# A change to a kernel

A Trainium2 kernel in Tile. Each change is traced through the code before it is run; then its result is given, and at the end why.

## The kernel

This version passes the check below. Parts that the changes do not touch are left out, as marked.

~~~python
from contextlib import ExitStack
import numpy as np
import concourse.bass as bass
import concourse.tile as tile
from concourse import mybir
from concourse.ap import dram_disjoint_views
from concourse.masks import make_identity
F32 = mybir.dt.float32
BF16 = mybir.dt.bfloat16
I32 = mybir.dt.int32
AF = mybir.ActivationFunctionType
ALU = mybir.AluOpType
# ... lines 13 to 15 left out
P = 128
C = 256
HW = 64
N = HW * HW
NT = N // P
NB = 512
NBLK = N // NB
TPB = NB // P
NH = 8
D = C // NH
NE = 8
PT = 9
GP = NH * PT
PADW = HW + 2
HH = HW // 2
HROWS = HH + 2
VW = HW + 4
WINS = (64, 32, 16)
TR, TCOL = 8, 16
HC = TCOL // 2
NU = HW // HC
# ... lines 37 to 39 left out
MT = 2 * P
# ... lines 41 to 54 left out
PR = {}
# ... lines 56 to 65 left out
def bc(ap, axis, n):
    ap = ap.unsqueeze(axis)
    shape = list(ap.shape)
    shape[axis] = n
    return ap.to_broadcast(shape)
class Net:
# ... lines 72 to 75 left out
    def constants(self, pool):
# ... lines 77 to 88 left out
        nc.gpsimd.affine_select(out=self.grp, in_=self.grp, pattern=[[-8, 16], [0, 8]], base=0,
                                channel_multiplier=1, compare_op=ALU.is_ge, fill=0.0)
        nc.gpsimd.affine_select(out=self.grp, in_=self.grp, pattern=[[8, 16], [0, 8]], base=7,
# ... lines 92 to 94 left out
    def weights(self, pool, names):
        for i, name in enumerate(names):
# ... lines 97 to 101 left out
    def rows(self, pool, first, last):
        lo, hi = PR[first].start, PR[last].stop
        pr = pool.tile([P, hi - lo], F32, tag=f"pr_{first}", name="pr", bufs=1)
        self.nc.scalar.dma_start(out=pr, in_=self.A["pr"][lo:hi].partition_broadcast(P))
        for name, at in PR.items():
            if lo <= at.start and at.stop <= hi:
                self.r[name] = pr[:, at.start - lo : at.stop - lo]
    def par(self, name, i=0, n=1):
        at = PP[name].start + i
# ... lines 111 to 113 left out
    def mm(self, out, pairs):
        for i, (lhsT, rhs) in enumerate(pairs):
            self.nc.tensor.matmul(out, lhsT, rhs, start=(i == 0), stop=(i == len(pairs) - 1))
    def rstd(self, pool, var, eps, tag):
# ... lines 118 to 121 left out
        nc.vector.reciprocal(r, r)
        return r
    def group_norm(self, x, dst):
        nc, tc = self.nc, self.tc
        with tc.tile_pool(name="gn", bufs=1) as pool:
# ... lines 127 to 135 left out
            for a, b in zip(dst(0), dst(1)):
                nc.vector.tensor_scalar(*a, mean[:, 0:1], r[:, 0:1], ALU.subtract, ALU.mult)
# ... lines 138 to 153 left out
    def layer_norm(self, pool, x, out, eps, on_act=False):
        nc = self.nc
        to = lambda i: out[i] if isinstance(out, list) else out[:, i, :]
# ... lines 157 to 165 left out
        nc.vector.reciprocal(r, r)
# ... lines 167 to 169 left out
        for i in range(n):
            if on_act:
                nc.scalar.activation(to(i), x[:, i, :], AF.Identity, bias=shift[:, i : i + 1], scale=r[:, i : i + 1])
            else:
                nc.vector.tensor_scalar(to(i), x[:, i, :], mv[:, i, 0:1], r[:, i : i + 1], ALU.subtract, ALU.mult)
        return r, (shift if on_act else None)
    def to_channels(self, ps_pool, tag, src, dst, *more, on_act=False):
        nc = self.nc
        for k in range(2):
            ps = ps_pool.tile([P, NB], F32, tag=tag, name="tr_ps")
            for i in range(TPB):
                for z, a in enumerate((src,) + more):
                    nc.tensor.matmul(ps[:, i * P : (i + 1) * P], a[:, i, k * P : (k + 1) * P], self.ident, is_transpose=True,
                                     start=(i == 0 and z == 0), stop=(i == TPB - 1 and z == len(more)))
            if k == 0 or on_act:
                nc.scalar.copy(dst[:, k, :], ps)
            else:
                nc.vector.tensor_copy(dst[:, k, :], ps)
    def consts0(self, pool):
        nc = self.nc
        self.head_at = pool.tile([P, NBLK, 4 * NBLK], F32, tag="head_at", name="head_at")
        nc.gpsimd.memset(self.head_at, 0.0)
# ... lines 192 to 198 stand in the diff
        nc = self.nc
        it_i = tmp.tile([P, 1], I32, tag="it_i", name="m_it")
        nc.gpsimd.iota(it_i, pattern=[[0, 1]], base=0, channel_multiplier=1)
        h_i = tmp.tile([P, 1], I32, tag="h_i", name="m_hi")
        nc.vector.tensor_scalar(h_i, it_i, 6, 3, ALU.logical_shift_right, ALU.logical_shift_left)
        c_i = tmp.tile([P, 1], I32, tag="c_i", name="m_ci")
        nc.vector.tensor_single_scalar(c_i, it_i, HC - 1, ALU.bitwise_and)
        w_i = tmp.tile([P, 1], I32, tag="w_i", name="m_wi")
        nc.vector.tensor_tensor(w_i, c_i, h_i, ALU.bitwise_or)
        r_i = tmp.tile([P, 1], I32, tag="r_i", name="m_ri")
        nc.vector.tensor_scalar(r_i, it_i, 3, TR - 1, ALU.logical_shift_right, ALU.bitwise_and)
        t_i = tmp.tile([P, 1], I32, tag="t_i", name="m_ti")
        nc.vector.tensor_single_scalar(t_i, it_i, 3, ALU.logical_shift_right)
        q_i = tmp.tile([P, TCOL], I32, tag="q_i", name="m_qi")
        nc.gpsimd.iota(q_i, pattern=[[1, TCOL]], base=0, channel_multiplier=0)
        qf = tmp.tile([P, TCOL], F32, tag="qf", name="m_q")
        nc.vector.tensor_copy(qf, q_i)
        def ahead(k_i, n):
            kf = tmp.tile([P, 1], F32, tag="kf", name="m_k")
# ... lines 218 to 221 left out
        d_row, d_col, d_tall, d_half = ahead(r_i, TR), ahead(w_i, TCOL), ahead(t_i, TR), ahead(c_i, HC)
        def inside(out, d, at, ws):
            lo, hi = float(-(ws // 2) - at), float(ws // 2 - 1 - at)
            nc.vector.tensor_single_scalar(out, d, lo, ALU.is_ge)
            nc.vector.scalar_tensor_tensor(out, d, hi, out, ALU.is_le, ALU.mult)
        M = {}
        for ws, nr, n in ((32, 2, 10), (16, 1, 14)):
            rows = tmp.tile([P, 3, TR], F32, tag="rows", name="m_rows")
            cols = tmp.tile([P, 5, TCOL], F32, tag="cols", name="m_cols")
            for i, di in enumerate((-nr, 0, nr)):
                inside(rows[:, i], d_row, TR * di, ws)
            for j in range(5):
                inside(cols[:, j], d_col, TCOL * (1 - j % 3), ws)
            halves = cols.rearrange("p j (h c) -> p (j h) c", c=HC)
            full = pool.tile([P, 3, n, TR, HC], BF16, tag=f"mask{ws}", name=f"mask{ws}")
            for to, of, m in ((0, 0, 10),) if ws == 32 else ((2, 1, 4), (8, 1, 3), (11, 2, 3)):
                for i in range(3):
                    nc.gpsimd.tensor_tensor(full[:, i, to : to + m], bc(bc(rows[:, i], 1, m), 3, HC), bc(halves[:, of : of + m], 2, TR), ALU.mult)
            M[ws] = full.rearrange("p i j r c -> p i j (r c)")
        for to, of in ((0, 0), (6, 4)):
            nc.gpsimd.tensor_copy(M[16][:, :, to : to + 2], bc(M[32][:, 1, of : of + 2], 1, 3))
        rows = tmp.tile([P, 10, TR], F32, tag="rows10", name="m_rows")
        for i in range(10):
            inside(rows[:, i], d_tall, -TR * (i - 4), 64)
        cols = tmp.tile([P, 2, HC], F32, tag="cols2", name="m_cols")
        for s, du in enumerate((-4, 4)):
            inside(cols[:, s], d_half, HC * du, 64)
        full = pool.tile([P, 2, 10, TR, HC], BF16, tag="mask_c", name="mask_c")
        for s in range(2):
            nc.gpsimd.tensor_tensor(full[:, s], bc(rows, 3, HC), bc(bc(cols[:, s], 1, TR), 1, 10), ALU.mult)
        M["c"] = full.rearrange("p s i r c -> p s i (r c)")
        rows = tmp.tile([P, 2, TR], F32, tag="rows2", name="m_rows")
        for s, di in enumerate((-4, 4)):
            inside(rows[:, s], d_row, TR * di, 64)
        hf = tmp.tile([P, 1], F32, tag="hf", name="m_h")
        nc.vector.tensor_copy(hf, h_i)
        near = tmp.tile([P, 10], F32, tag="near", name="m_near")
        nc.vector.memset(near, 1.0)
        nc.vector.tensor_scalar(near[:, 0:2], hf.to_broadcast([P, 2]), 0.0, None, ALU.is_equal)
        nc.vector.tensor_scalar(near[:, 8:10], hf.to_broadcast([P, 2]), 0.0, None, ALU.is_gt)
        full = pool.tile([P, 2, 10, TR, HC], BF16, tag="mask_r", name="mask_r")
        for s in range(2):
            nc.gpsimd.tensor_tensor(full[:, s], bc(bc(rows[:, s], 1, 10), 3, HC), bc(bc(near, 2, TR), 3, HC), ALU.mult)
        M["r"] = full.rearrange("p s i r c -> p s i (r c)")
        return M
    def layer0(self, xc, x, xd, done):
        nc, tc = self.nc, self.tc
        mom = self.mom
        with tc.tile_pool(name="l0", bufs=1) as pool, tc.tile_pool(name="l0d", bufs=1, space=DRAM) as dpool:
            q = [pool.tile([P, N], F32, tag=f"q{hf}", name=f"l0_q{hf}") for hf in range(2)]
            k = [pool.tile([P, N], F32, tag=f"k{hf}", name=f"l0_k{hf}") for hf in range(2)]
            v = pool.tile([P, NT, P], F32, tag="v", name="l0_v")
            dram = lambda nm, shape: [dpool.tile(shape, F32, tag=f"{nm}{hf}", name=f"l0_{nm}{hf}") for hf in range(2)]
            vd, fard, neard = dram("vd", [NT, P, P]), dram("fard", [P, NBLK, NU, D]), dram("neard", [P, NBLK, 4, D])
            od = dram("od", [P, NBLK, NU, P // 2])
            recd = dpool.tile([2, 3 * D, NB], F32, tag="recd", name="l0_recd")
            with tc.tile_pool(name="l0m", bufs=1) as tmp:
                M = self.masks0(pool, tmp)
            with tc.tile_pool(name="l0y", bufs=1) as ypool:
                self.consts0(ypool)
                y = ypool.tile([P, 2, N], F32, tag="y", name="l0_y")
                tiled = lambda a: a.rearrange("p (i u r c) -> p i r u c", i=NBLK, u=NU, r=TR)
                raster = lambda a: a.rearrange("p (i r u c) -> p i r u c", i=NBLK, r=TR, u=NU)
                self.group_norm(xc, lambda m: [(tiled(y[:, m])[:, i], raster(xc[:, m])[:, i]) for i in range(NBLK)])
                done()
                with (
                    tc.tile_pool(name="l0g", bufs=1) as gpool,
                    tc.tile_pool(name="l0a", bufs=2) as wp,
# ... lines 290 to 300 stand in the diff
                tc.tile_pool(name="l0_ps", bufs=1, space=PSUM) as ps,
            ):
# ... lines 303 to 317 stand in the diff
                self.later, self.second = [], []
                with tc.manual_schedule(engines={mybir.EngineType.PE}):
                    for hf in range(2):
                        go = [None, lambda: nc.sync.dma_start(out=v, in_=vd[1].rearrange("t p c -> p t c"))][hf]
                        done = [lambda: tall(1), lambda: None][hf]
                        self.half0(hf, q[hf], k[hf], v, vt, fard[hf], neard[hf], od[hf], recd[hf], M, bd, x, xd, st, wp, ps, go, done)
                    for go in self.second:
                        go()
                    while self.later:
                        self.later.pop(0)()
# ... lines 328 to 348 stand in the diff
                for j in range(2):
                    t = nb * TPB + i + j
                    self.mm(p[:, j].rearrange("p a c -> p (a c)"),
                            [(y[:, kt, t * P : (t + 1) * P], w["w_kv0"][:, kt, cols]) for kt in range(2)])
                nc.scalar.activation(kt4[:, i : i + 2, :], p[:, :, 0, :], AF.Sigmoid)
                ps_v.append(p[:, :, 1, :].rearrange("p t (h c) -> p t h c", c=D))
                nc.scalar.activation(sq[:, i : i + 2], ps_v[-1], AF.Square)
# ... lines 356 to 381 stand in the diff
            add(ends, first(a, 0, 1), first(a, 1, 1))
            two = out[:, 1:7:5]
            add(two, first(a, 2, 1), first(a, 3, 1))
            add(ends, ends, two)
            for i in range(1, 4):
                add(out[:, i], out[:, i - 1], a[:, i + 3])
                add(out[:, 7 - i], out[:, 8 - i], a[:, 4 - i])
        add(pairs, S[:, :, 0::2], S[:, :, 1::2])
        add(near[:, :7], pairs[:, :7], pairs[:, 1:])
        add(near[:, 7], pairs[:, 7], pairs[:, 6])
        add(near[:, 1:7], near[:, 1:7], pairs[:, :6])
        nc.sync.dma_start(out=neard, in_=near)
        seven(R, S)
# ... lines 395 to 441 stand in the diff
        def states(wi, n, src):
            b = bd[wi][n % 2]
            for h in range(4):
                hp = slice(h * D, (h + 1) * D)
                nc.sync.dma_start(out=b[hp, :, hp], in_=src[hp])
            return b
        q4 = q.rearrange("p (i u n) -> p i u n", i=NBLK, u=NU)
        k4 = k.rearrange("p (i u n) -> p i u n", i=NBLK, u=NU)
        wide = lambda i, j, qs, n: (lambda hp: k[hp, (4 * i + j) * P : (4 * i + j + 1) * P], lambda hp: v[:, 4 * i + j, hp], qs, n)
        rcp = {}
        def norms(I, wis):
            for wi in wis:
                b = wp.tile([P, NB], F32, tag="rcp", name="l0_rcp")
                at = wi * D + 4 * I
                nc.sync.dma_start(out=b, in_=bc(recd[at : at + 4, :], 1, D))
                rcp.setdefault(I, {})[wi] = b
        for u in range(NU):
            s, uk = (1, u + 4) if u < 4 else (0, u - 4)
            b = states(0, u, fard[:, :, u, :])
            kt = wp.tile([P, NBLK, HB], F32, tag="kc", name="l0_kc")
            nc.sync.dma_start(out=kt, in_=k4[:, :, uk, :])
            kt = kt.rearrange("p i n -> p (i n)")
            jobs = []
            for ik in range(4):
                i0, i1 = max(0, 2 * ik - 4), min(NBLK - 1, 2 * ik + 5)
                n = i1 - i0 + 1
                piece = (lambda hp, ik=ik, kt=kt: kt[hp, ik * P : (ik + 1) * P], lambda hp, ik=ik, uk=uk: vt[:, ik, uk, hp],
                         q4[:, i0 : i1 + 1, u, :], n)
                mask = M["c"][:, s, i0 - 2 * ik + 4 : i1 - 2 * ik + 5, :]
                jobs.append(([piece], self.plain(HB, mask), [("a", HB, 0, n, i0, 1, 0, 1)]))
            def keep(accs, u=u):
                o = wp.tile([P, NBLK, HB], F32, tag="far", name="l0_o64")
                nc.scalar.copy(o.rearrange("p i n -> p (i n)"), accs["a"])
                nc.sync.dma_start(out=od[:, :, u, :], in_=o)
            self.region0({"a": (HB, [(b[:, i, :], q4[:, i, u, :], i) for i in range(NBLK)])}, jobs, wp, ps, keep, go if u == 0 else None)
        for I in range(NBLK):
            rows_of = lambda part, got={}, I=I: lambda accs: self.out_rows(hf, I, accs, got.get("o"), rcp[I], x, xd, st, wp, ps, part)
            norms(I, (0,))
            got = {}
            def cols_of(got=got, I=I):
                got["o"] = wp.tile([P, NU, HB], F32, tag="far", name="l0_far")
                nc.sync.dma_start(out=got["o"], in_=od[:, I])
            di, s = (4, 1) if I < 4 else (-4, 0)
            at = lambda j, u0, n: wide(I + di, j, q4[:, I, u0 : u0 + n, :], n)
            jobs = []
            for pieces, mask in (
                ([(3, 4, 4), (0, 0, 4)], bc(M["r"][:, s, 4, :], 1, NU)),
                ([(1, 0, 7), (0, 4, 1)], M["r"][:, s, 2:10, :]),
                ([(3, 3, 1), (2, 1, 7)], M["r"][:, s, 0:8, :]),
            ):
                jobs.append(([at(*p) for p in pieces], self.plain(HB, mask),
                             [("a", HB, z, n, u0, 1, sum(p[2] for p in pieces[:z]), 1) for z, (_, u0, n) in enumerate(pieces)]))
            self.region0({"a": (HB, [])}, jobs, wp, ps, rows_of(0, got), cols_of)
            if I == 0:
                done()
            norms(I, (1, 2))
            b = states(1, I, neard[:, I])
            jobs = []
            for di in (-2, 2, -1, 0, 1):
                if not 0 <= I + di < NBLK:
                    continue
                at = lambda j, t0, n: wide(I + di, j, q4[:, I, 2 * t0 : 2 * (t0 + n), :], 2 * n)
                edge = M[32][:, 1 + di // 2 if abs(di) == 2 else 1]
                both = M[16][:, 1 + di] if abs(di) < 2 else None
                if abs(di) == 2:
                    jobs.append(([at(0, 0, 2), at(3, 2, 2)], self.plain(P, edge[:, 2:10]), [("b", P, 0, 2, 0, 1, 0, 1), ("b", P, 1, 2, 2, 1, 2, 1)]))
                    for j in (1, 2):
                        jobs.append(([at(j, j - 1, 3)], self.plain(P, edge[:, 0:6]), [("b", P, 0, 3, j - 1, 1, 0, 1)]))
                else:
                    ends = self.halves(edge, P)[:, 0:3:2]
                    jobs.append(([at(3, 2, 2), at(0, 0, 2)],
                                 [("v", P, slice(0, 4, 3), ends, slice(0, 2)), ("v", HB, slice(1, 7), both[:, 8:14], slice(4, 10)),
                                  ("v3", P, slice(0, 4, 3), ends, slice(0, 2)),
                                  ("g2", P, slice(0, 4, 3), ends, slice(0, 2)), ("g", HB, slice(1, 7), both[:, 8:14], slice(4, 10))],
                                 [("b", P, 0, 1, 2, 1, 0, 1), ("b", P, 1, 1, 1, 1, 1, 1), ("c", HB, 0, 3, 5, 1, 4, 1), ("c", HB, 1, 3, 0, 1, 7, 1)]))
                    for j in (1, 2):
                        jobs.append(([at(j, j - 1, 3)],
                                     [("v", None, None, both[:, 0:8], slice(0, 2)), ("v3", P, slice(0, 3, 2), ends, slice(0, 4, 3)),
                                      ("g2", None, None, both[:, 0:8], slice(0, 2)), ("g3", HB, slice(1, 5), both[:, 2:6], slice(2, 6))],
# ... lines 521 to 531 left out
    def plain(self, kind, mask):
        n = mask.shape[1] * (P // 2) // kind
        mask = self.halves(mask, kind)
        return [("v", kind, slice(0, n), mask, slice(0, n)), ("g", kind, slice(0, n), mask, slice(0, n))]
    def region0(self, full, jobs, wp, ps, after, before=None):
        nc = self.nc
        HB = P // 2
        accs, seen = {}, {nm: {f[2] for f in fs} for nm, (_, fs) in full.items()}
        left = {nm: sum(o[0] == nm for job in jobs for o in job[2]) for nm in full}
        heads = [(pair, j, slice((2 * pair + j) * D, (2 * pair + j + 1) * D)) for j in range(2) for pair in range(2)]
        def first(i):
            pieces, parts, _ = jobs[i]
            n = sum(p[3] for p in pieces)
            s = {}
            for z, (key, _, qs, m) in enumerate(pieces):
                at = sum(p[3] for p in pieces[:z])
                for pair, j, hp in heads:
                    if z == 0:
                        s[pair, j] = ps.tile([P, NU, HB], F32, tag="s", name="l0_s", bufs=6)[:, :n, :]
                    nc.tensor.matmul(s[pair, j][:, at : at + m, :], key(hp), qs[hp], start=(z == 0), stop=(z == len(pieces) - 1))
# ... lines 552 to 554 left out
            to = lambda pair, j, kind, at: self.halves(sms[pair][:, j, :8] if kind is None else sms[pair][:, j], kind)[:, at]
# ... lines 556 to 572 left out
        def second(i, sms):
            pieces, _, subs = jobs[i]
# ... lines 575 to 582 left out
            for nm, wide, z, t, at, step, of, skip in subs:
                left[nm] -= 1
                to = [at + step * y for y in range(t)]
# ... lines 586 to 606 left out
    def out_rows(self, hf, I, accs, o64, rcp, x, xd, st, wp, ps, part):
# ... lines 608 to 616 left out
        cols = slice(I * NB, (I + 1) * NB)
# ... lines 618 to 626 left out
        def project(m):
            def go():
                p = ps.tile([P, NB], F32, tag="cx", name="l0_x_ps")
                self.mm(p, [(w["w_out0"][:, wi * 2 + hf, m * P : (m + 1) * P], o[:, wi, :]) for wi in range(3)])
                pv = p.rearrange("p (u r c) -> p u r c", u=NU, r=TR)
                xv = xs[:, m, :].rearrange("p (r u c) -> p u r c", r=TR, u=NU)
                nc.vector.tensor_add(xv, xv, pv)
                if hf == 1:
                    nc.vector.bn_stats(st[m][:, I, :], xs[:, m, :])
                if m == 1:
                    nc.sync.dma_start(out=xd.rearrange("m p n -> p m n")[:, :, cols], in_=xs)
# ... lines 638 to 648 left out
    def layer1(self, t, xd):
        nc, tc = self.nc, self.tc
        with tc.tile_pool(name="l1", bufs=1) as pool:
# ... lines 652 to 656 left out
            with tc.tile_pool(name="l1g", bufs=3) as gpool:
                mean, r = self.group_scale(gpool, self.mom)
                nc.vector.tensor_sub(mean, mean, self.par("bout0", 0, 2))
                for i in range(NBLK):
# ... lines 661 to 663 left out
                    for h in range(2):
                        lo, hi = max(TR * i, 0 if h == 0 else HH - 1), min(TR * i + TR, HH + 1 if h == 0 else HW)
# ... lines 666 to 672 left out
            with (
                tc.tile_pool(name="l1v", bufs=1) as vpool,
                tc.tile_pool(name="l1d", bufs=1, space=DRAM) as dpool,
# ... lines 676 to 679 left out
    def layer1_near(self, y, t, xd, pool, dpool, wp, ps):
        nc, w = self.nc, self.w
        bn_s, bn_t = self.bn(pool)
        vt = dpool.tile([VW, VW, C], F32, tag="vt", name="vt")
        zero = pool.tile([P, 2 * C], F32, tag="zero", name="zero")
        nc.gpsimd.memset(zero, 0.0)
        for at in (0, VW - 2):
# ... lines 687 to 689 left out
        def values(b):
            vs = wp.tile([P, TPB, C], F32, tag="vs", name="l1_v", bufs=2)
            for i in range(0, TPB, 2):
                p = ps.tile([P, 2, C], F32, tag="acc", name="l1_v_ps", bufs=2)
                for j in range(2):
                    r = b * TPB + i + j
                    for kt in range(2):
                        for h in range(2):
                            nc.tensor.matmul(p[h * HW : (h + 1) * HW, j, :], y[:, kt, h, r + 1, 1 : HW + 1],
                                             w["w_in1"][:, kt, :], start=(kt == 0), stop=(kt == 1))
                nc.vector.tensor_add(vs[:, i : i + 2, :], p, bc(self.row("b_in"), 1, 2))
            for h in range(2):
                r0 = HH * h + b * TPB + 2
                nc.sync.dma_start(out=vt[2 : HW + 2, r0 : r0 + TPB, :], in_=vs[h * HW : (h + 1) * HW])
# ... lines 704 to 714 left out
        with self.tc.manual_schedule(engines={mybir.EngineType.PE}):
# ... lines 716 to 752 left out
    def near_offsets(self, b, y, wp, ps):
        nc, w = self.nc, self.w
        R = TPB
# ... lines 756 to 773 left out
        def norm():
# ... lines 775 to 778 left out
            for i in range(2):
                n.append(wp.tile([P, 2, C], F32, tag="n", name="l1_n"))
# ... lines 781 to 783 left out
        def turn(i):
            fT.append(wp.tile([P, 2, 2, P], F32, tag="fT", name="fT"))
# ... lines 786 to 799 left out
    def near_weights(self, b, om, spare, wp):
        nc = self.nc
        R, K3 = TPB, 3 * NH
# ... lines 803 to 838 left out
        def rows(dy):
            ts = [term(dy - ky, ky) for ky in range(3) if 0 <= dy - ky < 3]
# ... lines 841 to 849 left out
    def near_products(self, b, xd, t, wg, vks, chunk, bn_s, bn_t, wp, ps):
        nc, w = self.nc, self.w
        R = TPB
        sx = wp.tile([P, 2, 2, R, HW], F32, tag="sx", name="l1_sx")
        held = {}
# ... lines 855 to 864 left out
        def unit(r, dy):
# ... lines 866 to 874 left out
            if dy == 4:
                pr = held["pr4"]
            else:
                pr = wp.tile([P, 5, NH, D], F32, tag="pr", name="l1_pr", bufs=3)
# ... lines 879 to 906 left out
    def layer1_any(self, xc, t):
        nc, tc, w = self.nc, self.tc, self.w
        with (
            tc.tile_pool(name="l1a", bufs=1) as pool,
            tc.tile_pool(name="l1ad", bufs=1, space=DRAM) as dpool,
        ):
# ... lines 913 to 922 left out
            ):
# ... lines 924 to 928 left out
                for i in range(NPOS // P):
                    pt = tpool.tile([P, NH, 4, D], F32, tag="pt", name="pt")
                    for dy in range(2):
                        ps = ps_t.tile([P, 2, C], F32, tag="ps", name="pt_ps")
# ... lines 933 to 938 left out
                        dst = pt[:, :, 2 * dy : 2 * dy + 2, :]
# ... lines 940 to 949 left out
    def deform(self, xc, ypad, table, pool):
# ... lines 951 to 962 left out
        base = pool.tile([P, 2, T4, GP], F32, tag="base", name="base")
# ... lines 964 to 969 left out
        with (
            tc.tile_pool(name="l1aw", bufs=1) as wp,
            tc.tile_pool(name="l1ag", bufs=2) as gpool,
            tc.tile_pool(name="l1a_ps", bufs=2, space=PSUM) as ps,
        ):
            for b in range(NBLK):
# ... lines 976 to 999 left out
                near = wp.tile([P, 2, T4, GP], I32, tag="near", name="near")
# ... lines 1001 to 1009 left out
                at = wp.tile([P, T4, GP], F32, tag="at", name="at")
# ... lines 1011 to 1024 left out
                right = wp.tile([P, T4, GP], F32, tag="right", name="right")
# ... lines 1026 to 1074 left out
    def attn2(self, t, S):
        nc, tc = self.nc, self.tc
        with tc.tile_pool(name="a2", bufs=1) as pool:
            A = {}
            A["qk"] = pool.tile([P, NT, 2 * C], F32, tag="qk", name="a2_qk")
# ... lines 1080 to 1093 left out
            ):
                self.rows(wp, "b_qkv2", "b_qkv2")
                stages = [self.attn2_project(b, t, A, wg_bd, wp, ps) for b in range(NBLK)]
                go = lambda b, *names: [stages[b][nm]() for nm in names if 0 <= b < NBLK]
# ... lines 1098 to 1125 left out
    def kv_blocks(self, pool, kv_bd, wg_bd):
# ... lines 1127 to 1135 left out
        for h in range(4):
            hp = slice(h * D, (h + 1) * D)
# ... lines 1138 to 1147 left out
    def attn2_project(self, b, t, A, wg_bd, wp, ps):
        nc, w = self.nc, self.w
        tiles = slice(b * TPB, (b + 1) * TPB)
        pairs = slice(2 * b, 2 * b + 2)
        heads = lambda x: x.rearrange("p t (h d) -> p t h d", d=D)
        of = lambda nm: A[nm].rearrange("p a s h -> p s a h")[:, pairs]
        by_tile = lambda x: x.rearrange("p (s a) h -> p s a h", a=2)
        q, k, v = A["qk"][:, tiles, 0:C], A["qk"][:, tiles, C:], A["v"][:, tiles, :]
        vT = A["vT"][:, :, b * NB : (b + 1) * NB]
        room = lambda: wp.tile([P, TPB, C], F32, tag="room", name="a2_room", bufs=3)
        held = {}
# ... lines 1159 to 1170 left out
        def lengths():
            ss = wp.tile([P, 2, TPB, NH], F32, tag="ss", name="a2_ss")
# ... lines 1173 to 1203 left out
            nc.scalar.copy(of("gate"), by_tile(g))
# ... lines 1205 to 1209 left out
    def attn2_fac(self, A):
        nc, tc = self.nc, self.tc
        NS, L = NT // 2, 2 * P
# ... lines 1213 to 1215 left out
        ):
# ... lines 1217 to 1222 left out
            rows = ps.tile([P, 2, 2, P], F32, tag="rows", name="a2_rows")
# ... lines 1224 to 1229 left out
            def carry(ends, scan, first):
                R = pool.tile([P, len(ends), NS], F32, tag="R", name="a2_R")
# ... lines 1232 to 1285 left out
    def attn2_sum(self, t, A, ked, wp, ps, route):
        nc, w = self.nc, self.w
        tri = self.triangle(wp)
        qTs, sms, before, cTs = {}, {}, {}, {}
        two = lambda u: slice(2 * u, 2 * u + 2)
        keys = lambda ti: A["qk"][:, ti, C:]
# ... lines 1292 to 1299 left out
                    nc.tensor.transpose(p[:, m, j, :], A["qk"][:, 2 * u + j, m * P : (m + 1) * P], self.ident)
            qTs[u] = wp.tile([P, 2, 2, P], F32, tag="qT", name="a2_qT")
            nc.scalar.copy(qTs[u], p)
        def scores(u):
            sms[u] = []
            for pair in range(2):
                s = ps.tile([P, 2, 2, 2, P], F32, tag="s", name="a2_s", bufs=2)
                for m in range(2):
                    for j in range(2):
                        for i in range(2):
                            hp = slice((2 * pair + i) * D, (2 * pair + i + 1) * D)
# ... lines 1311 to 1322 left out
                before[ti + 1] = wp.tile([P, 2, P], F32, tag="before", name="a2_before", bufs=4)
# ... lines 1324 to 1327 left out
        def context(u):
            c = ps.tile([P, 2, 2, P], F32, tag="c", name="a2_c_ps")
            def earlier(j, first):
                for m in range(2):
                    for h in range(4):
                        hp = slice(h * D, (h + 1) * D)
                        nc.tensor.matmul(c[hp, m, j, :], before[2 * u + j][hp, m, hp], qTs[u][hp, m, j, :], start=(first and m == 0), stop=False)
            def within(j, first):
                for m in range(2):
                    for h in range(4):
                        hp = slice(h * D, (h + 1) * D)
# ... lines 1339 to 1362 left out
        with self.tc.manual_schedule(engines={mybir.EngineType.PE}):
# ... lines 1364 to 1386 left out
    def attn2_any(self, t):
        nc, tc, w = self.nc, self.tc, self.w
        with tc.tile_pool(name="a2", bufs=1) as pool:
            ctxt = pool.tile([P, NT, C], F32, tag="ctxt", name="ctxt")
            sim = pool.tile([P, NT, NH], F32, tag="sim", name="sim")
            gate = pool.tile([P, NT, NH], F32, tag="gate", name="gate")
# ... lines 1393 to 1398 left out
            ):
                for b in range(NBLK):
                    tiles = slice(b * TPB, (b + 1) * TPB)
# ... lines 1402 to 1411 left out
    def attn2_chunks(self, t, ctxt, sim, gate):
# ... lines 1413 to 1418 left out
        ):
# ... lines 1420 to 1427 left out
            for b in range(NBLK):
                tiles = slice(b * TPB, (b + 1) * TPB)
# ... lines 1430 to 1448 left out
                ss = wp.tile([P, TPB, 2 * NH], F32, tag="ss", name="a2_ss")
# ... lines 1450 to 1472 left out
                    before = wp.tile([P, 2, P], F32, tag="before", name="a2_before")
# ... lines 1474 to 1497 left out
    def attn2_scans(self, sim, gate, fac):
# ... lines 1499 to 1502 left out
        ):
            rows = []
# ... lines 1505 to 1542 left out
        self.before = pool.tile([P, P], F32, tag="before", name="before")
# ... lines 1544 to 1557 left out
        self.base = pool.tile([P, NE], F32, tag="base", name="base")
# ... lines 1559 to 1564 left out
    def top2(self, pool, lg, hot, w, e1):
        nc = self.nc
        T = lg.shape[1]
# ... lines 1568 to 1595 left out
        tiles = slice(t0, t0 + T)
        small = lambda p: p[:, : T * NE].rearrange("p (i e) -> p i e", e=NE)
        flat = lambda a: a.rearrange("p i e -> p (i e)")
# ... lines 1599 to 1637 left out
        at = room("f_at")[:, :T]
# ... lines 1639 to 1643 left out
        nc.vector.tensor_copy(S["to"][:, :, tiles], place)
# ... lines 1645 to 1681 left out
        rows = tl([NE], "rows")
# ... lines 1683 to 1813 left out
        tiles = list(tiles)
        nc.scalar.activation(wp.tile([P, 1], F32, tag="g", name="f_gelu", bufs=1), self.one, AF.Gelu)
        ld = {i: load(i) for i in tiles[:ahead]}
        xT = turn(ld[tiles[0]][0])
        to = where(tiles[0], ld[tiles[0]][0])
# ... lines 1819 to 1868 left out
    def attn3(self, t, S):
# ... lines 1870 to 1872 left out
        with (
            tc.tile_pool(name="a3", bufs=1) as pool,
            tc.tile_pool(name="a3d", bufs=1, space=DRAM) as dpool,
        ):
# ... lines 1877 to 1899 left out
            ):
# ... lines 1901 to 1908 left out
                def add(b):
                    y = room()[:, : 2 * TPB * C].rearrange("p (r i c) -> p r i c", r=2, c=C)
                    self.outputs(b, y)
                    part = t[:, b * TPB : (b + 1) * TPB, :]
                    for r in range(2):
                        nc.vector.tensor_tensor(part, part, y[:, r], ALU.add)
# ... lines 1915 to 1980 left out
                    kt = wp.tile([P, 8, P], F32, tag="kt", name="a3_kt", bufs=4)
# ... lines 1982 to 1996 left out
                def scores(g):
# ... lines 1998 to 2001 left out
                    A = {i: kt[:, z, :] for i, z in zip(range(1, 8), (1, 3, 7, 2, 4, 5, 6))}
# ... lines 2003 to 2026 left out
                def values(g):
                    b, j = divmod(g, NPAIR)
                    if j == 0:
                        acc[b] = [ps.tile([P, 2, QB], F32, tag=f"o{z}", name=f"a3_o{z}_ps") for z in "abcd"]
                    ra, rb, rc, rd = acc[b]
                    e, et = es.pop(g)
                    for out, i, right, side in (
                        (ra[:, 0], 2, e[:, 0], 0), (ra[:, 1], 3, et[:, 2], 1), (rd[:, 0], 0, e[:, 3], 2), (rb[:, 0], 4, et[:, 0], 0),
                        (rb[:, 1], 5, et[:, 1], 1), (rc[:, 0], 6, e[:, 2], 0), (rc[:, 1], 1, et[:, 3], 1),
                    ):
                        nc.tensor.matmul(out, vs[:, j, i, :], right, start=(j == 0 and side != 1), stop=(j == NPAIR - 1 and side != 0))
                    if j == NPAIR - 1:
                        oT = oTs[b] = wp.tile([P, 2, 2, QB], F32, tag="oT", name="a3_oT", bufs=1)
                        flat = oT.rearrange("p m h n -> p (m h) n")
                        u1, u2 = small("u1"), small("u2")
                        nc.scalar.copy(u1, ra[:, 0])
                        nc.vector.tensor_tensor(u2, u1, ra[:, 1], ALU.add)
                        together(u1, u2, rd[:, 0], rb, rc, flat[:, 0], flat[:, 1:3], flat[:, 3])
# ... lines 2045 to 2197 left out
    def run(self, x, out):
        tc, nc = self.tc, self.nc
        with tc.tile_pool(name="const", bufs=1) as cpool, ExitStack() as left:
# ... lines 2201 to 2208 left out
            dpool = left.enter_context(tc.tile_pool(name="imgd", bufs=1, space=DRAM))
# ... lines 2210 to 2279 left out
    cols = lambda a: a.reshape(-1, P).T
    w_om = cat([i["L1_conv_w_off"], i["L1_conv_w_mask"]], 1)
    b_om = cat([i["L1_conv_b_off"], i["L1_conv_b_mask"]])
    at = np.arange(2 * GP).reshape(NH, PT, 2).transpose(2, 1, 0).reshape(-1)
# ... lines 2284 to 2320 left out
    pr = {
        "ln_g": i["L1_conv_ln_g"], "ln_b": i["L1_conv_ln_b"],
        "b_om": b_om, "b_omp": b_om[by_point],
        "b_qkv2": cat([i["L2_attn_wq_b"], i["L2_attn_wk_b"], i["L2_attn_wv_b"]]),
        "qk_scale": i["L2_attn_qk_norm_scale"].reshape(-1), "wg_b": i["L2_attn_wg_b"],
        "bv3": i["L3_attn_bv"], "bg3": i["L3_ffn_bg"], "b_in": i["L1_conv_b_in"], "wo_b": i["L2_attn_wo_b"],
# ... lines 2327 to 2329 left out
def kernel(**inputs):
# ... lines 2331 to 2335 left out
    A = {}
    feed = {}
    for name, a in arrays.items():
        A[name] = nc.dram_tensor(f"in_{name}", a.shape, mybir.dt.from_np(a.dtype), kind="ExternalInput").ap()
# ... lines 2340 to 2345 left out
~~~

## The check

Each version is built for the chip and then run in the instruction-level simulator with its race detector on. The run must end, and the outputs must be finite and agree with the reference within bounds. A version can fail by a data race, a semaphore race, a deadlock, NaN or inf, wrong values, a read of memory that it has not written, or a refusal by the build. The simulator fills memory that was never written with NaN and refuses most reads of bytes that still belong to an earlier tile. Tile gives a tile its slot at its first write; tiles of one tag take their slots in the order in which the code first writes them, while other ready work may be reordered; a deadlock over slots is found when the kernel is built. The race detector takes semaphore waits and drains, with what follows from them, as order. Queue order serves between TensorE's matmuls and transposes, except in the row-tile case below; on another engine it does not order a compute instruction's write after an earlier compute instruction's read, whatever the distance. It also counts as data races, when nothing orders them, two engines on one PSUM bank and 32-partition quadrant, reads included; two matmuls from different row tiles of one tiling mode into one bank and quadrant; and two Pool instructions in which different Q7 cores both read or both write the same 16 partitions, the cores being counted from each operand's start partition. A wait on an engine's compute instruction covers its earlier compute instructions. Most reads of SBUF or PSUM bytes last written under another tensor's name are refused, padding included.

## Change 1, to the kernel above

~~~diff
--- before.py
+++ after.py
@@ -192,7 +192,7 @@
         for h in range(4):
             flat = self.head_at[h * D : (h + 1) * D].rearrange("p a b -> p (a b)")
             nc.gpsimd.memset(flat[:, h : h + 36 * (NBLK - 1) + 1 : 36], 1.0)
-        self.gate = pool.tile([P, TR, HW], F32, tag="gate", name="gate")
+        self.gate = pool.tile([P, TR, HW + 1], F32, tag="gate", name="gate")
         nc.gpsimd.memset(self.gate, 1.0)
         nc.gpsimd.memset(self.gate[:, :, 0:1], 0.0)
     def masks0(self, pool, tmp):
@@ -290,11 +290,14 @@
                     tc.tile_pool(name="l0a_ps", bufs=2, space=PSUM) as ps,
                 ):
                     self.weights(ypool, ["w_qk0", "w_kv0"])
-                    for hf in range(2):
-                        S = gpool.tile([P, NBLK, NU, D], F32, tag="S", name="l0_S")
-                        self.project0(hf, y, q[hf], k[hf], None if hf else v, vd[hf], S, wp, ps)
-                        self.sums0(S, fard[hf], neard[hf], gpool)
-                        self.norms0(q[hf], k[hf], recd[hf], gpool, wp, ps)
+                    T = gpool.tile([P, HW + 1, HW + 1], F32, tag="T", name="l0_T")
+                    nc.gpsimd.memset(T[:, 0, :], 0.0)
+                    nc.gpsimd.memset(T[:, 1:, 0:1], 0.0)
+                    ET = mybir.EngineType
+                    with tc.manual_schedule(engines={ET.PE, ET.DVE, ET.Activation, ET.Pool}):
+                        for hf in range(2):
+                            S = gpool.tile([P, NBLK, NU, D], F32, tag=f"S{hf}", name="l0_S")
+                            self.prep0(hf, y, q[hf], k[hf], None if hf else v, vd[hf], S, fard[hf], neard[hf], recd[hf], T, gpool, wp, ps)
             with (
                 tc.tile_pool(name="l0o", bufs=1) as wop,
                 tc.tile_pool(name="l0w", bufs=2) as wp,
@@ -303,15 +306,14 @@
                 vt = wop.tile([P, 4, NU, P], F32, tag="vt", name="l0_vt")
                 def tall(hf):
                     by_rows = vd[hf].rearrange("(i b j) (h n) c -> b n i j h c", b=2, j=4, h=2)
-                    for b in range(2):
-                        for i in range(4):
-                            (nc.sync, nc.scalar)[b].dma_start(
-                                out=vt[b * HW : (b + 1) * HW, i].rearrange("p (j h) c -> p j h c", h=2), in_=by_rows[b][:, i])
+                    for u in (4, 5, 6, 7, 0, 1, 2, 3):
+                        for b in range(2):
+                            (nc.sync, nc.scalar)[b].dma_start(out=vt[b * HW : (b + 1) * HW, :, u], in_=by_rows[b][:, :, u // 2, u % 2])
                 tall(0)
                 self.weights(wop, ["w_out0"])
                 bd = [[wp.tile([P, (NU, 4)[wi], P], F32, tag=f"bd{wi}{i}", name=f"l0_bd{wi}", bufs=1) for i in range(2)] for wi in range(2)]
                 for b in bd[0] + bd[1]:
-                    nc.gpsimd.memset(b, 0.0)
+                    (nc.vector if b is bd[0][0] else nc.gpsimd).memset(b, 0.0)
                 self.zero = wop.tile([P, CX], I32, tag="zero", name="zero")
                 nc.gpsimd.memset(self.zero, 0)
                 st = [pool.tile([P, NBLK, 6], F32, tag=f"st{m}", name="l0_st") for m in range(2)]
@@ -328,21 +330,32 @@
                 for m in range(2):
                     nc.vector.bn_aggr(mom[:, m, :], st[m])
                     nc.vector.tensor_add(mom[:, m, 0:1], mom[:, m, 0:1], self.par("bout0", m))
-    def project0(self, hf, y, q, k, v, vd, S, wp, ps):
+    def prep0(self, hf, y, q, k, v, vd, S, fard, neard, recd, T, pool, wp, ps):
         nc, w = self.nc, self.w
-        for dst, base in ((k, C), (q, 0)):
+        blk = lambda nb: slice(nb * NB, (nb + 1) * NB)
+        def channels(dst, nb, base, also=None):
+            p = ps.tile([P, NB], F32, tag="qk", name="l0_qk_ps", bufs=3)
             cols = slice(base + hf * P, base + hf * P + P)
-            for nb in range(NBLK):
-                p = ps.tile([P, NB], F32, tag="qk", name="l0_qk_ps", bufs=3)
-                self.mm(p, [(w["w_qk0"][:, kt, cols], y[:, kt, nb * NB : (nb + 1) * NB]) for kt in range(2)])
-                nc.scalar.activation(dst[:, nb * NB : (nb + 1) * NB], p, AF.Sigmoid)
-        cols = slice(hf * 2 * P, (hf + 1) * 2 * P)
-        for nb in range(NBLK):
-            ts = slice(nb * TPB, (nb + 1) * TPB)
-            vb = wp.tile([P, TPB, P], F32, tag="vb", name="l0_vb") if v is None else v[:, ts, :]
+            self.mm(p, [(w["w_qk0"][:, kt, cols], y[:, kt, blk(nb)]) for kt in range(2)])
+            if also is not None:
+                nc.scalar.activation(also, p.rearrange("p (u r c) -> p r u c", u=NU, r=TR), AF.Sigmoid)
+            nc.scalar.activation(dst[:, blk(nb)], p, AF.Sigmoid)
+        q5 = q.rearrange("p (i u r c) -> p i r u c", i=NBLK, u=NU, r=TR)
+        rows = T[:, 1:].rearrange("p (i r) x -> p i r x", r=TR)
+        add = lambda o, a: nc.vector.tensor_tensor(o, o, a, ALU.add)
+        for i in range(NBLK):
+            channels(k, i, C, rows[:, i, :, 1:].rearrange("p r (u c) -> p r u c", c=HC))
+            at = rows[:, i].rearrange("p r x -> p (r x)")
+            nc.vector.tensor_tensor_scan(at, self.gate.rearrange("p r x -> p (r x)"), at, 0.0, ALU.mult, ALU.add)
+        for r in range(1, TR):
+            add(rows[:, :, r], rows[:, :, r - 1])
+        for i in range(1, NBLK):
+            add(rows[:, i], bc(rows[:, i - 1, TR - 1], 1, TR))
+        def keys(nb):
             kt4 = wp.tile([P, TPB, P], F32, tag="kt", name="l0_kt")
             ss = wp.tile([P, TPB, 4], F32, tag="ss", name="l0_ss")
             sq = wp.tile([P, TPB, 4, D], F32, tag="sq", name="l0_sq")
+            cols = slice(hf * 2 * P, (hf + 1) * 2 * P)
             ps_v = []
             for i in range(0, TPB, 2):
                 p = ps.tile([P, 2, 2, P], F32, tag="kv", name="l0_kv_ps", bufs=4)
@@ -356,26 +369,76 @@
             nc.vector.tensor_reduce(ss, sq, AX.X, ALU.add)
             nc.vector.tensor_scalar_max(ss, ss, 1e-24)
             nc.scalar.activation(ss, ss, AF.Sqrt)
+            return kt4, ss, ps_v
+        def values(nb, kt4, ss, ps_v):
+            ts = slice(nb * TPB, (nb + 1) * TPB)
+            vb = wp.tile([P, TPB, P], F32, tag="vb", name="l0_vb") if v is None else v[:, ts, :]
             nc.vector.reciprocal(ss, ss)
             for i, p in zip(range(0, TPB, 2), ps_v):
                 vs = vb[:, i : i + 2, :].rearrange("p t (h c) -> p t h c", c=D)
                 nc.vector.tensor_mul(vs, p, bc(ss[:, i : i + 2], 3, D))
             nc.sync.dma_start(out=vd[ts].rearrange("t p c -> p t c"), in_=vb)
-            sums = [ps.tile([P, TPB, P], F32, tag="qk", name="l0_S_ps", bufs=3) for _ in range(2)]
+            return kt4, vb
+        def tiles(nb, kt4, vb):
+            sums = [ps.tile([P, TPB, D], F32, tag="qk", name="l0_S_ps", bufs=3) for _ in range(2)]
             for i in range(TPB):
-                for b, p in enumerate(sums):
-                    half = slice(b * HW, (b + 1) * HW)
-                    self.mm(p[:, i, :], [(kt4[half, i, :], vb[half, i, :])])
+                for h in range(4):
+                    for b, p in enumerate(sums):
+                        half, hp = slice(b * HW, (b + 1) * HW), slice(h * D, (h + 1) * D)
+                        self.mm(p[hp, i, :], [(kt4[half, i, hp], vb[half, i, hp])])
             for b, p in enumerate(sums):
-                for h in range(4):
-                    hp = slice(h * D, (h + 1) * D)
-                    nc.scalar.copy(S[hp, nb, b::2, :], p[hp, :, hp])
+                nc.scalar.copy(S[:, nb, b::2, :], p)
+        def boxes(i):
+            found = []
+            for ws in WINS:
+                half, ni = ws // 2, ws // 2 // TR
+                d = T[:, TR * (i + ni) : TR * (i + ni + 1)] if i + ni < NBLK else bc(T[:, HW], 1, TR)
+                if i >= ni:
+                    hi, d = d, wp.tile([P, TR, HW + 1], F32, tag="d", name="l0_d")
+                    (nc.vector if ws == 16 else nc.gpsimd).tensor_tensor(d, hi, T[:, TR * (i - ni) : TR * (i - ni + 1)], ALU.subtract)
+                e = wp.tile([P, TR, HW - HC], F32, tag="e", name="l0_e")[:, :, : HW - half]
+                mid = HW - 2 * half
+                if mid > 0:
+                    nc.vector.tensor_tensor(e[:, :, :mid], d[:, :, 2 * half : HW], d[:, :, :mid], ALU.subtract)
+                nc.vector.tensor_tensor(e[:, :, mid:], bc(d[:, :, HW], 2, half), d[:, :, mid : mid + half], ALU.subtract)
+                found.append((ni, d[:, :, half : 2 * half], e))
+            return found
+        def weighed(i, found):
+            prs = []
+            wide = lambda a: a.rearrange("p r (u c) -> p r u c", c=HC)
+            for ni, left, right in found:
+                pr = wp.tile([P, NU, TR, HC], F32, tag="prq", name="l0_prq", bufs=3)
+                to = pr.rearrange("p u r c -> p r u c")
+                nc.vector.tensor_tensor(to[:, :, :ni], wide(left), q5[:, i, :, :ni], ALU.mult)
+                nc.vector.tensor_tensor(to[:, :, ni:], wide(right), q5[:, i, :, ni:], ALU.mult)
+                prs.append(pr.rearrange("p u r c -> p (u r c)"))
+            return prs
+        nrm = ps.tile([P, NB], F32, tag="nrm", name="l0_nrm_ps", bufs=1)
+        def norms(i, prs):
+            for wi, pr in enumerate(prs):
+                nc.tensor.matmul(nrm[wi * D : (wi + 1) * D, :], self.head_at[:, i, :], pr, start=(i == 0), stop=(i == NBLK - 1))
+        behind = []
+        for nb in range(NBLK):
+            channels(q, nb, 0)
+            got = keys(nb)
+            found = boxes(nb)
+            for go in behind:
+                go()
+            prs = weighed(nb, found)
+            vals = values(nb, *got)
+            behind = [lambda nb=nb, vals=vals: tiles(nb, *vals), lambda nb=nb, prs=prs: norms(nb, prs)]
+        for go in behind:
+            go()
+        rec = pool.tile([3 * D, NB], F32, tag="rec", name="l0_rec")
+        nc.vector.tensor_scalar_add(rec, nrm[: 3 * D], 1e-6)
+        nc.vector.reciprocal(rec, rec)
+        nc.sync.dma_start(out=recd, in_=rec)
+        self.sums0(S, fard, neard, pool)
     def sums0(self, S, fard, neard, pool):
         nc = self.nc
         add = lambda o, a, b: nc.gpsimd.tensor_tensor(o, a, b, ALU.add)
-        pairs = pool.tile([P, NBLK, 4, D], F32, tag="pairs", name="l0_pairs")
-        near = pool.tile([P, NBLK, 4, D], F32, tag="near", name="l0_near")
         R = pool.tile([P, NBLK, NU, D], F32, tag="R", name="l0_R")
+        pairs, near = R[:, :, :4], R[:, :, 4:]
         def seven(out, a):
             first = lambda x, i, z: x[:, i : i + 5 : 4] if z else x[:, i]
             ends = out[:, 0:8:7]
@@ -395,47 +458,6 @@
         cols = lambda x: x.rearrange("p i u e -> p u i e")
         seven(cols(S), cols(R))
         nc.sync.dma_start(out=fard, in_=S)
-    def norms0(self, q, k, recd, pool, wp, ps):
-        nc = self.nc
-        T = pool.tile([P, HW + 1, HW], F32, tag="T", name="l0_T")
-        nc.gpsimd.memset(T[:, 0, :], 0.0)
-        k5 = k.rearrange("p (i u r c) -> p i r u c", i=NBLK, u=NU, r=TR)
-        flat = lambda a: a.rearrange("p r x -> p (r x)")
-        rows = T[:, 1:].rearrange("p (i r) x -> p i r x", r=TR)
-        for i in range(NBLK):
-            nc.scalar.copy(rows[:, i].rearrange("p r (u c) -> p r u c", c=HC), k5[:, i])
-            nc.vector.tensor_tensor_scan(flat(rows[:, i]), flat(self.gate), flat(rows[:, i]), 0.0, ALU.mult, ALU.add)
-        add = lambda o, a: nc.vector.tensor_tensor(o, o, a, ALU.add)
-        for r in range(1, TR):
-            add(rows[:, :, r], rows[:, :, r - 1])
-        for i in range(1, NBLK):
-            add(rows[:, i], bc(rows[:, i - 1, TR - 1], 1, TR))
-        p = ps.tile([P, NB], F32, tag="nrm", name="l0_nrm_ps", bufs=1)
-        for i in range(NBLK):
-            prs = []
-            for ws in WINS:
-                half, ni = ws // 2, ws // 2 // TR
-                a, b = half + 1, HW - half + 1
-                d = T[:, TR * (i + ni) : TR * (i + ni + 1)] if i + ni < NBLK else bc(T[:, HW], 1, TR)
-                if i >= ni:
-                    hi, d = d, wp.tile([P, TR, HW], F32, tag="d", name="l0_d", bufs=1)
-                    nc.vector.tensor_tensor(d, hi, T[:, TR * (i - ni) : TR * (i - ni + 1)], ALU.subtract)
-                e = wp.tile([P, TR, HW], F32, tag="e", name="l0_e")
-                nc.scalar.copy(e[:, :, :a], d[:, :, half - 1 : half - 1 + a])
-                if b > a:
-                    nc.vector.tensor_tensor(e[:, :, a:b], d[:, :, a + half - 1 : b + half - 1], d[:, :, a - half - 1 : b - half - 1], ALU.subtract)
-                at = max(a, b)
-                nc.vector.tensor_tensor(e[:, :, at:], bc(d[:, :, HW - 1], 2, HW - at), d[:, :, at - half - 1 : HW - half - 1], ALU.subtract)
-                pr = wp.tile([P, NU, TR, HC], F32, tag="prq", name="l0_prq", bufs=3)
-                nc.vector.tensor_tensor(pr.rearrange("p u r c -> p r u c"), e.rearrange("p r (u c) -> p r u c", c=HC),
-                                        q[:, i * NB : (i + 1) * NB].rearrange("p (u r c) -> p r u c", u=NU, r=TR), ALU.mult)
-                prs.append(pr.rearrange("p u r c -> p (u r c)"))
-            for wi, pr in enumerate(prs):
-                nc.tensor.matmul(p[wi * D : (wi + 1) * D, :], self.head_at[:, i, :], pr, start=(i == 0), stop=(i == NBLK - 1))
-        rec = pool.tile([3 * D, NB], F32, tag="rec", name="l0_rec")
-        nc.vector.tensor_scalar_add(rec, p[: 3 * D], 1e-6)
-        nc.vector.reciprocal(rec, rec)
-        nc.sync.dma_start(out=recd, in_=rec)
     def half0(self, hf, q, k, v, vt, fard, neard, od, recd, M, bd, x, xd, st, wp, ps, go, done):
         nc, w = self.nc, self.w
         HB = P // 2
~~~

### Trace

1. Hunks in the diff's order.
 - `consts0`: gate grows from [P, 8, 64] to [P, 8, 65].
 - `layer0` preparation: one T [P, 65, 65] shared by both halves, two Pool memsets of it, `manual_schedule` over PE, DVE, Activation and Pool, and S under tags S0 and S1.
 - `tall`: sixteen DMAs split by u and b. The memset of `bd[0][0]` moves to the Vector engine.
 - `project0` becomes `prep0`: `channels` with an extra sigmoid into T, the scan over 65 columns, `keys`, `values`, `tiles` with [P, 4, 32] sums, `boxes`, `weighed`, `norms`. Tags are qk (3), kv (4), nrm (1), kt, ss, sq, vb, d, e at the pool's default, and prq (3).
 - `sums0`: pairs and near become the two halves of R. `norms0` is removed.

2. T and the scan. `nc.gpsimd.memset(T[:, 0, :], 0.0)` and `nc.gpsimd.memset(T[:, 1:, 0:1], 0.0)` write row 0 and column 0. `channels(k, i, C, rows[:, i, :, 1:]...)` writes columns 1 to 64. Every byte is written under T's name before the scan reads it. Gate is 0 in column 0 and T is 0 there, so the state restarts at each row: 0 * state + 0 = 0. Column 0 stays 0 through the row additions, so half 1 finds it valid. The two flat operands both have 8 * 65 = 520 elements.

3. PSUM space. qk has 3 banks, kv 4, nrm 1, which makes 8. A sums tile holds 4 * 32 * 4 = 512 bytes and takes one padded bank. All eight are used and none is exceeded.

4. Do the tiled matmuls in `tiles` collide? `self.mm(p[hp, i, :], [(kt4[half, i, hp], vb[half, i, hp])])` has K = 64 from partition 0 or 64, and M = 32 at one quadrant. Row half b writes only `sums[b]`, its own bank, so within one call of `tiles` two row tiles do not share a bank. Each product is a one-matmul group that overwrites its own 32 columns; its start flag clears bits, not data. The copy to `S[:, nb, b::2, :]` takes 4 by 32 from 4 by 32. No bank conflict here.

5. nrm. For nb = 0 the three matmuls start in quadrants 0, 1 and 2; for 1 to 7 they accumulate. The other matmuls issued in between use other banks, so the bits persist. `nrm[: 3 * D]` reads 96 written partitions. Half 1's first write can follow the read of half 0, which stands earlier in the order.

6. Slots of the delayed work, order fixed by `manual_schedule`. kt(0) is written in `keys(0)` and read in `tiles(0)` during trip 1, after kt(1) has been written; two are live. kt(2) is written in trip 2, after `tiles(0)`. vb in half 1 goes the same way: vb(1) is written while vb(0) has already been read by `tiles(0)`. prq: trip 0 writes three, `norms(0)` reads them in trip 1 before `weighed(1)` writes three more. kv: two per trip, freed by `values` in the same trip. These all close with their buffer counts.

7. Does the same hold for e? The pool is `tc.tile_pool(name="l0a", bufs=2) as wp`. The line is `e = wp.tile([P, TR, HW - HC], F32, tag="e", name="l0_e")` with no `bufs`, so there are two slots. `boxes(0)` runs `for ws in WINS`, that is 64, 32, 16.
 - ws = 64: half 32, mid 0. e0 is first written by the Vector subtraction of `d[:, :, mid : mid + half]`. Slot 0.
 - ws = 32: half 16, mid 32. e1 is written. Slot 1.
 - ws = 16: half 8, mid 48. e2's first write needs a slot.
 e0 sits in `found`, and its reader is `nc.vector.tensor_tensor(to[:, :, ni:], wide(right), q5[:, i, :, ni:], ALU.mult)` in `weighed`. That is called only after `found = boxes(nb)` has returned, hence after e2's writes.

8. Could the scheduler pull e0's reader forward? Both e2's writes and that reader are `nc.vector` instructions, and the Vector engine is listed in `engines={ET.PE, ET.DVE, ET.Activation, ET.Pool}`, which keeps its written order. e2's write waits for e0's release, e0's release waits for the multiply, and the multiply stands behind e2's write. That cycle exists in the first trip of half 0, whatever the timing. The removed `norms0` consumed e inside the `ws` loop, so there two slots were enough.

9. d has the same fault later. `if i >= ni` with ni = 4, 2, 1 gives no d at i = 0, one at i = 1, two at i = 2 and 3, three at i = 4. `d[:, :, half : 2 * half]` is kept in `found` as `left`, so the third d at i = 4 waits for the first d's reader in `weighed(4)`, which comes after the Vector subtraction that needs the third d. This is a second cycle, met after that of e.

10. Arithmetic of `boxes`. For a column c below half the value is d[c + half], given by `left`. For c = half + x with x < mid it is d[2 * half + x] - d[x]. Beyond that it is d[64] - d[x]. Widths are 32, 48, 56, within 56, and ni * 8 equals half for each window. The values would be right.

11. `sums0`. near is R[:, :, 4:], sent out by DMA before `seven(R, S)` overwrites R. The tile's tracked accesses make Pool wait for that DMA. pairs and near do not overlap. That aliasing is sound.

12. `tall` writes all of vt: 8 values of u times 2 halves, each with 4 values of i. The Vector memset of `bd[0][0]` is a legal SBUF write.

13. Space. Changes in bytes, before padding: T +260, S +8192, pairs and near -8192, d 2 * 2080 - 2048 = +2112, e 2 * 1792 - 2 * 2048 = -512, gate +32; net +1892. Printed pools alive here come to roughly 205 KiB against about 208 KiB usable. The constant pool and what remains of the images are in lines left out, so the total cannot be formed and a refusal for space stays possible.

14. Weighing. The cycle on e is certain on every schedule allowed by the fixed Vector order and is found while building. The cycle on d comes after it. The unseen space total is the only earlier rival. The forecast is a deadlock over slots of tag e, with three live tiles for two slots.

Verdict before the run: it deadlocks (chance of passing: 4 in 100).

### Result

The version deadlocked.

~~~text
DeadlockException: Deadlock detected!
Tile l0_e_429 (needed by I-430, InstTensorTensor from kernel.py::402) is waiting for a slot of tag 'e' of pool 'l0a' (bufs=2); all of that tag's slots are held by l0_e_424, l0_e_426.
If the tiles on a line above must be live at the same time, raise bufs= for their tag or give some of them another tag.
  line 2364, in kernel: with tile.TileContext(nc) as tc:
~~~

## Trying a fix

Steps 7 and 8 found this: `l0_e_424` and `l0_e_426` hold both slots of `e`, and the subtraction I-430 needs a third before `weighed` reads the first. Step 9's fault on `d` is the same slip. Interleaving both functions per window cures both; third buffers add 3872 bytes.

~~~diff
--- before.py
+++ after.py
@@ -390,10 +390,9 @@
                 nc.scalar.copy(S[:, nb, b::2, :], p)
         def boxes(i):
-            found = []
             for ws in WINS:
                 half, ni = ws // 2, ws // 2 // TR
                 d = T[:, TR * (i + ni) : TR * (i + ni + 1)] if i + ni < NBLK else bc(T[:, HW], 1, TR)
                 if i >= ni:
-                    hi, d = d, wp.tile([P, TR, HW + 1], F32, tag="d", name="l0_d")
+                    hi, d = d, wp.tile([P, TR, HW + 1], F32, tag="d", name="l0_d", bufs=1)
                     (nc.vector if ws == 16 else nc.gpsimd).tensor_tensor(d, hi, T[:, TR * (i - ni) : TR * (i - ni + 1)], ALU.subtract)
                 e = wp.tile([P, TR, HW - HC], F32, tag="e", name="l0_e")[:, :, : HW - half]
@@ -402,6 +401,5 @@
                     nc.vector.tensor_tensor(e[:, :, :mid], d[:, :, 2 * half : HW], d[:, :, :mid], ALU.subtract)
                 nc.vector.tensor_tensor(e[:, :, mid:], bc(d[:, :, HW], 2, half), d[:, :, mid : mid + half], ALU.subtract)
-                found.append((ni, d[:, :, half : 2 * half], e))
-            return found
+                yield ni, d[:, :, half : 2 * half], e
         def weighed(i, found):
             prs = []
~~~

As a generator, `boxes` emits one window and `weighed` multiplies it before the next, after `behind` has run. One `d` and two `e` slots then suffice, and the three `prq` tiles are read before their reuse. One `d` buffer takes 2080 bytes off the net +1892, so space drops below the passing kernel's. What remains is a hidden fault elsewhere in the change, such as a race or a left-out line. Chance of passing: 86 in 100.

The patched version passed the check.

The run confirms that the patched version builds and passes the check; it was not run on a chip. The patch cures the fault: as a generator, `boxes` hands each `e` and `d` to its reader before the next window. It gives up computing all windows ahead and the second `d` buffer. That `bufs=1` serves space, not the cycle, and was not tested alone. Third buffers for both tags were another remedy for the cycle; they were not tried.

## Why change 1 failed

The rule that decides is that a tile's first write waits for a slot, and that a listed engine under `manual_schedule` keeps its written order. The first comes from the message; the second is read from the engines that the `manual_schedule` line lists, and the reported deadlock agrees with it, since the reader was not moved ahead to free a slot. Before the change, `norms0` read each `e` and `d` inside the `ws` loop, so the freeing reads stood ahead of the next tile's first write.

On a chip. The build stops while the instructions are being ordered, so no program exists and nothing reaches a chip.

The trace in hindsight. The forecast was right, by the true cause. Steps 7 and 8 decided it. The second fault, step 9, also counts correctly, but no run met it: the first build stopped at `e`, and the patched version reads `d` inside the loop as well. Step 13's growth recounts to 260 + 8192 - 8192 + 2112 - 512 + 32 = 1892 bytes before padding. Its total of roughly 205 KiB rested on weight shapes taken from their uses, since the lines that load them are left out, and it did not include the constant pool or the images. The patched version holds one `d` buffer fewer, 2080 bytes, so its growth at this stage, before padding, is 1892 - 2080 = -188 bytes. Its pass shows that this smaller footprint fits.

To carry over. When a loop that made and consumed a tile is split into one function that makes all tiles and a later one that reads them, count the tiles of each tag live at the hand-over against `bufs`, above all where `manual_schedule` fixes the order of the engine that both writes and frees them.
